# A change to a kernel

A Trainium2 kernel in raw Bass. Each change is traced through the code before it is run; then its result is given, and at the end why.

## The inputs

From the reference program:

~~~python
kernel_name = 'mk_xattn_ffn_d2_seqx_r8_d1ad93'
~~~

The reference program's inputs, by name, type and shape:

~~~text
x: float32 [4, 256, 256]
ctx_1024: float32 [4, 256, 128]
mask_BxS2_bf1: bool [4, 256]
L0_xattn_in_proj_w: float32 [256, 128]
L0_xattn_conv_w: float32 [256, 4]
L0_xattn_conv_b: float32 [256]
L0_xattn_x_proj_w: float32 [40, 256]
L0_xattn_dt_proj_w: float32 [256, 8]
L0_xattn_dt_proj_b: float32 [256]
L0_xattn_A_log: float32 [256, 16]
L0_xattn_D: float32 [256]
L0_ffn_gate_w: float32 [32, 256]
L0_ffn_w_gate_proj: float32 [32, 96, 256]
L0_ffn_w_up_proj: float32 [32, 96, 256]
L0_ffn_w_down_proj: float32 [32, 256, 96]
L1_xattn_Wq: float32 [256, 2048]
L1_xattn_Wk: float32 [128, 1024]
L1_xattn_Wv: float32 [128, 1024]
L1_xattn_Wo: float32 [2048, 256]
L1_ffn_centroids: float32 [16, 256]
L1_ffn_gate_bias: float32 [16]
L1_ffn_wg_s: float32 [256, 256]
L1_ffn_wu_s: float32 [256, 256]
L1_ffn_wd_s: float32 [256, 256]
L1_ffn_wg: float32 [16, 256, 128]
L1_ffn_wu: float32 [16, 256, 128]
L1_ffn_wd: float32 [16, 128, 256]
~~~

## The kernel

This version passes the check below. Parts that the changes do not touch are left out, as marked.

~~~python
from contextlib import ExitStack
import concourse.bass as bass
from concourse import mybir
F32 = mybir.dt.float32
F32R = mybir.dt.float32r
U8 = mybir.dt.uint8
ALU = mybir.AluOpType
ACT = mybir.ActivationFunctionType
AX_X = mybir.AxisListType.X
P = 128
BATCHES, SEQ, WIDTH = 4, 256, 256
TOKENS = BATCHES * SEQ
CHUNKS = TOKENS // P
HALVES = 2
HT = TOKENS // HALVES
HC = CHUNKS // HALVES
HB = BATCHES // HALVES
WH = WIDTH // P
CTX = 128
DI, DS, DC, DR = 256, 16, 4, 8
EH = DI // P
# ... lines 22 to 28 left out
HEADS, KV_HEADS, HD = 16, 8, 128
# ... lines 30 to 39 left out
SPLIT, MORE_SPLIT = 4, 2
# ... lines 41 to 43 left out
WHOLE, PLAIN = 4, 14
PAUSED = (8, 12)
EARLY_ROUTES = 2
LOG_CAP = 60.0
FOLD_RAW = 5
# ... lines 49 to 51 left out
PAIRS = (BLOCKS + 1) // 2
# ... lines 53 to 64 left out
        self.engine, self.sem, self.passed = engine, sem, {}
    def wait_ge(self, name, count):
        if count > self.passed.get(name, 0):
            self.engine.wait_ge(self.sem(name), count)
            self.passed[name] = count
class Chain:
    def __init__(self, waits, name):
        self.waits, self.name, self.count = waits, name, 0
    def step(self, instruction):
        self.count += 1
        instruction.then_inc(self.waits.sem(self.name), 1)
    def settle(self):
        self.waits.wait_ge(self.name, self.count)
# ... lines 78 to 81 left out
def build(nc, x, ctx_t, key_mask, in_proj_t, ssm_small, x_proj_t, dt_proj_t, gate_t, centroids_t, gate_bias,
          ffn0_w, attn_proj_w, attn_out_w, ffn1_w, out):
    stack = ExitStack()
    with stack:
        sem = Signals(nc, stack)
        top, region_of = [(nc.sbuf_base + 63) // 64 * 64], {}
        def place(name, shape, dtype=F32):
            size = 1
            for n in shape[1:]:
                size *= n
            size *= 1 if dtype == U8 else 4
            t = nc.alloc_sbuf_tensor_at(name, shape, dtype, offset=top[0])
            region_of[name] = top[0]
            top[0] += (size + 31) // 32 * 32
            return t
        def split_pair(name, shape):
            return (place(name + "_hi", shape, F32R), place(name + "_lo", shape, F32R))
        identity = place("identity", [P, P])
        x_tok = place("x_tok", [P, CHUNKS, WIDTH])
        ctx_sb = place("ctx_sb", [P, TOKENS])
        in_proj_sb = place("in_proj_sb", [P, DI])
        small_sb = place("small_sb", [P, EH, DC + 3 + DS])
        x_proj_sb = place("x_proj_sb", [P, EH, DR + 2 * DS])
        dt_proj_sb = place("dt_proj_sb", [DR, DI])
        decay = place("decay", [P, EH, DS])
# ... lines 107 to 122 left out
        xt_whole = place("xt_whole", [P, WH, HT])
        acc_sb = place("acc_sb", [P, WH, HT])
        logits = place("logits", [P, HC, E0])
# ... lines 126 to 136 left out
        top[0] = region_of["hidden0_hi"]
        fold_raw = [place(f"fold_raw{i}", [P, PIECE + WO_PIECE]) for i in range(2)]
        assert top[0] <= region_of["route_bc0"]
        top[0] = region_of["xt_hi0"]
        fold_raw += [place(f"fold_raw{i}", [P, PIECE + WO_PIECE]) for i in range(2, FOLD_RAW)]
        assert top[0] <= region_of["xt_whole"]
        top[0] = region_of["route_bc0"]
        fold_t = [place(f"fold_t{i}", [P, PIECE]) for i in range(2)]
        assert top[0] <= end
        top[0] = region_of["w2_hi"]
        fold_sb = [place(f"fold_sb{i}", [P, 2 * WO_PIECE]) for i in range(2)]
        assert top[0] <= region_of["gated0"]
        top[0] = region_of["gated0"]
        ones = place("ones", [P, P])
        dt_row = place("dt_row", [1, DI])
        assert top[0] <= region_of["hidden0_hi"]
# ... lines 153 to 158 stand in the diff
            w_whole.append(place(f"w_whole{i}", [P, PIECE]))
        hidden_whole = []
        for i in range(len(hidden_split)):
            top[0] = region_of[f"hidden{i}_hi"]
            hidden_whole.append(place(f"hidden_whole{i}", [P, HT]))
        top[0] = end
        shared_region = top[0]
        u_sb = place("u_sb", [P, HALVES, EH, HT])
        delta = place("delta", [P, HALVES, EH, HT])
        delta_u = place("delta_u", [P, HALVES, EH, HT])
        z_gate = place("z_gate", [P, CHUNKS, WIDTH])
        x_dbl = place("x_dbl", [DR + 2 * DS, TOKENS])
# ... lines 171 to 188 left out
        top[0] = shared_region
# ... lines 190 to 201 left out
        top[0] = region_of["gated0"]
        q_split = [split_pair(f"q_t{i}", [P, HT]) for i in range(4)]
        assert top[0] <= shared_region
        top[0] = (nc.sbuf_usable_end - 4 * E1 * PIECE) // 32 * 32
# ... lines 206 to 208 left out
        top[0] = region_of["experts"]
        experts_lo = place("experts_lo", [P, E1 * 3, WIDTH], F32R)
        top[0] = region_of["route_bc3"] + 4 * HT - 4 * E1 * 2 * WIDTH
# ... lines 212 to 214 left out
        top[0] = region_of["xt_whole"]
        nothing = place("nothing", [P, WIDTH])
        every = place("every", [P, P])
        earlier = place("earlier", [P, P])
# ... lines 219 to 231 left out
        top[0] = region_of["in_proj_sb"]
        sel_sums = place("sel_sums", [P, HC, E1])
        assert top[0] <= region_of["small_sb"]
        top[0] = attention_end
        slots_in = [place(f"slots_in{i}", [P, 2, WIDTH]) for i in range(3)]
        assert top[0] <= region_of["experts"]
        top[0] = region_of["ctx_hi"]
# ... lines 239 to 243 left out
        top[0] = region_of["mask_bias"]
# ... lines 245 to 247 left out
        top[0] = region_of["scores0"]
        slots_lo = [place(f"slots_lo{i}", [P, WH, 2 * P], F32R) for i in range(2)]
        back = [place(f"back{i}", [P, WIDTH]) for i in range(TOP1 * HC)]
# ... lines 251 to 253 left out
        top[0] = region_of["slots_out2"] + 4 * 2 * WIDTH
        shared_gated.append(place("shared_gated1", [P, HT]))
        assert top[0] <= region_of["scores0"]
        top[0] = region_of["w_raw0"]
# ... lines 258 to 260 left out
        top[0] = max(attention_end, experts_end)
        assert max(scan_end, top[0]) <= nc.sbuf_usable_end, (scan_end, top[0], nc.sbuf_usable_end)
        banks = stack.enter_context(nc.psum_tensor("bank", [P, 8, 512], F32))
        bank = [banks[:, i, :] for i in range(8)]
# ... lines 265 to 274 left out
        conv_w = [small_sb[:, :, j] for j in range(DC)]
        conv_b, skip_d, dt_bias = (small_sb[:, :, DC + j] for j in range(3))
# ... lines 277 to 404 left out
                return ((3, 3), (3, 3), (3, 7), (4, 5))[u - U0]
            return 4 + 2 * (u % 2), 5 + 2 * (u % 2)
        def router_of(k):
# ... lines 408 to 415 stand in the diff
            folded += len(folds_at[n])
        FOLDED = folded
# ... lines 418 to 425 stand in the diff
            at = Waits(e, sem)
            held, misc_taken = {}, [0]
            def take(b, freed):
                if b in held:
                    at.wait_ge(*held[b])
                held[b] = freed
                return bank[b]
            def misc(key, freed, ring=(0, 1)):
# ... lines 434 to 460 stand in the diff
                ps = take(dt_bank(h, c), ("delta", 2 * h + c + 1))
                e.matmul(ps[:, :], dt_row[0:1, c * P:(c + 1) * P],
                         ones[0:1, :].unsqueeze(1).broadcast_to([1, HC, P]), start=True, stop=False)
            def y_sum(h, n):
                tile = read_out[3 if n < 0 else n % 4]
                at.wait_ge(*(("skip", h + 1) if n < 0 else ("read", h * DS + n + 1)))
                for b in range(HB):
                    ps = take(b, ("y_added", 2 * h + b + 1)) if n < 0 else bank[b]
                    for l in range(SEQ // P):
                        for c in range(EH):
# ... lines 471 to 510 left out
            def route_logits_whole():
                at.wait_ge("xt_whole", WH)
# ... lines 513 to 516 left out
                last.then_inc(sem("logits"), 1)
# ... lines 518 to 526 left out
                last.then_inc(sem("logits"), 1)
# ... lines 528 to 605 left out
            def spread_route(u):
                at.wait_ge("route_rows", 1)
                at.wait_ge("consts", 7)
# ... lines 609 to 611 left out
            def count_earlier(k, ring=(0, 1)):
                r = router_of(k)
                at.wait_ge("sel_sums", r - 1)
                at.wait_ge("consts", 17)
# ... lines 616 to 636 left out
            def fold_turn(g):
                raw = fold_raw[g % FOLD_RAW]
                at.wait_ge("consts", 3)
                at.wait_ge(f"ld_fold{g % FOLD_RAW}", 32 * (g // FOLD_RAW + 1))
                for k, (b, n) in enumerate(zip(fold_banks(2 * g), (4, 2))):
                    ps = take(b, ("fold_t", 2 * g + k + 1))
                    for j in range(n):
                        cut = slice((4 * k + j) * P, (4 * k + j + 1) * P)
                        last = e.transpose(ps[:, j * P:(j + 1) * P], raw[:, cut], identity[:, :])
                    last.then_inc(sem("fold_turn"), 1)
            def fold_multiply(g):
                raw, turned = fold_raw[g % FOLD_RAW], fold_t[g % 2]
                at.wait_ge("fold_t", 2 * g + 2)
                b, other = fold_banks(2 * g + 1)
                ps = take(b, ("fold_sb", 2 * g + 1))
                for j in range(GROUP * WH):
                    last = e.matmul(ps[:, j * P:(j + 1) * P], turned[:, j * P:(j + 1) * P], turned[:, 4 * P:5 * P],
                                    start=True, stop=True)
# ... lines 655 to 678 stand in the diff
                    fold(k)
            for k in range(FOLDED, FOLD_STEPS):
                fold(k)
# ... lines 682 to 892 left out
            down(U0 + 3)
        @block.scalar
        def _(e):
# ... lines 896 to 909 stand in the diff
            def activate_delta(h):
                for c in range(EH):
                    at.wait_ge("dt", 2 * h + c + 1)
                    e.activation(delta[:, h, c, :], bank[dt_bank(h, c)][:, :], ACT.Exp).then_inc(sem("dt_exp"), 1)
                    at.wait_ge("dt_exp", 2 * h + c + 1)
                    e.activation(delta[:, h, c, :], delta[:, h, c, :], ACT.Ln, bias=1.0).then_inc(sem("dt_log"), 1)
            def scan_decay(h, n):
                i = h * DS + n
                at.wait_ge("decay_ready", 2)
                at.wait_ge("delta", 2 * h + 2)
# ... lines 920 to 922 left out
                else:
                    at.wait_ge("consts", 12)
# ... lines 925 to 930 left out
                last.then_inc(sem("decay"), 1)
            def normalise_z(h):
                at.wait_ge("shift", h + 1)
                at.wait_ge(f"ld_x{h}", 16)
                for t in range(h * HC, (h + 1) * HC):
                    last = e.activation(z_gate[:, t, :], x_tok[:, t, :], ACT.Identity, bias=z_shift[:, t:t + 1],
                                        scale=rstd[h][:, t - h * HC:t - h * HC + 1])
                last.then_inc(sem("z_norm"), 1)
            def activate_z():
                for b in range(BATCHES):
                    at.wait_ge("z_turn", b + 1)
# ... lines 942 to 948 stand in the diff
                    at.wait_ge("u", 2 * h + c + 1)
                    last = e.activation(read_out[3][:, c, :], u_sb[:, h, c, :], ACT.Copy, scale=skip_d[:, c:c + 1])
                last.then_inc(sem("skip"), 1)
            def round_weights(p):
                if p >= PIECES or p < WHOLE:
                    return
                n = pieces[p].shape[-1]
                r = (p - WHOLE) % RAW
                at.wait_ge(f"ld_raw{r}", 16 * ((p - WHOLE) // RAW + 1))
                if split_slot[p] >= SPLIT:
                    at.wait_ge("y_added", HB)
                elif split_before[p] is None and split_slot[p] < 2:
                    at.wait_ge("down", 2 * split_slot[p] + 2)
                elif split_before[p] is None:
                    for i in range(2):
                        at.wait_ge(f"fold_stored{i}", 16 * KV_HEADS // 2)
# ... lines 965 to 977 left out
            def move_logits(k):
                r = router_of(k)
                n = E0 if r < 2 else E1
                at.wait_ge("logits", r + 1)
# ... lines 982 to 1004 left out
            def normalise_x(k, chunks=range(HC)):
                h = half_of(k)
                at.wait_ge("shift", HALVES + SCALAR_NORMS.index(k) + 1)
                at.wait_ge("x_turn", 2 * (k - 2))
                for j in chunks:
                    last = e.activation(x_norm[:, j, :], x_tok[:, h * HC + j, :], ACT.Identity,
                                        bias=x_shift[:, j:j + 1], scale=rstd[h][:, j:j + 1])
# ... lines 1012 to 1027 left out
            def activate_gate(u):
# ... lines 1029 to 1032 left out
                e.activation(gated_of(u)[:, :], bank[gate_up_banks(u)[0]][:, :], ACT.Silu).then_inc(sem("silu"), 1)
# ... lines 1034 to 1043 left out
                    copy(fold_t[g % 2][:, first:end], bank[b][:, 0:end - first], "fold_t")
            def fold_copy(g):
                at.wait_ge(f"fold_stored{g % 2}", 16 * (g // 2))
# ... lines 1047 to 1080 stand in the diff
                    copy_fold(k)
                if n >= DS - 2:
                    for k in range(2):
# ... lines 1084 to 1087 left out
            for k in range(FOLDED, FOLD_STEPS):
# ... lines 1089 to 1098 left out
            def keep_route(u):
                at.wait_ge("spread", u + 1)
                at.wait_ge("fold", 2 * KV_HEADS)
# ... lines 1102 to 1132 left out
            def round_projected(g, q):
                if g < GROUPS:
                    j = GROUP * g + q
                    at.wait_ge("q", j + 1)
                    at.wait_ge("scores", HB * (j - 3))
# ... lines 1138 to 1148 left out
            def soften(i):
                at.wait_ge("masked", 2 * i + 2)
                at.wait_ge("probs_turn", i - 2)
                for r in range(2):
                    last = e.activation(probs[i % 3][:, r, :], scores_sb[i % 2][:, r, :], ACT.Exp, scale=-1.0,
                                        bias=row_min[i % 2][:, r:r + 1], accum_out=row_sum[i % 3][:, r:r + 1])
# ... lines 1155 to 1254 left out
        def _(e):
            at = Waits(e, sem)
            own = Chain(at, "vector_chain")
            def flat2(t):
# ... lines 1259 to 1278 stand in the diff
                own.settle()
                for j in range(HC):
                    own.step(e.bn_aggr(mean_var[h][:, j, :], stats[h][:, j, :]))
                own.settle()
                e.tensor_scalar(rstd[h][:, :], mean_var[h][:, :, 1], LN_EPS, None, ALU.add).then_inc(sem("var"), 1)
            def normalise_x(k):
# ... lines 1285 to 1290 left out
                for j in range(HC):
                    last = e.tensor_scalar(x_norm[:, j, :], x_tok[:, h * HC + j, :], mean_var[h][:, j, 0:1],
                                           rstd[h][:, j:j + 1], ALU.subtract, ALU.mult)
                last.then_inc(sem("x_norm"), 1)
            def find_x_shift(k):
# ... lines 1296 to 1298 left out
                e.scalar_tensor_tensor(out=x_shift[:, :], in0=mean_var[h][:, :, 0], scalar=-1.0, in1=rstd[h][:, :],
                                       op0=ALU.mult, op1=ALU.mult).then_inc(sem("shift"), 1)
            def find_z_shift(h):
# ... lines 1302 to 1323 stand in the diff
                e.tensor_tensor(drive[i % 2][:, :, :], delta_u[:, h, :, :],
                                b_rows[i % 3][:, :].unsqueeze(1).broadcast_to([P, EH, HT]),
                                ALU.mult).then_inc(sem("drive"), 1)
            def scan_state(h, n):
                i = h * DS + n
                at.wait_ge("decay", i + 1)
# ... lines 1330 to 1332 left out
                e.tensor_tensor_scan(flat2(state[i % 2][:, :, :]), flat2(factor[:, :, :]),
                                     flat2(drive[i % 2][:, :, :]), 0.0, ALU.mult, ALU.add).then_inc(sem("state"), 1)
            def scan_read(h, n):
# ... lines 1336 to 1341 left out
                e.tensor_tensor(read_out[n % 4][:, :, :], state[i % 2][:, :, :],
                                c_rows[i % 3][:, :].unsqueeze(1).broadcast_to([P, EH, HT]),
                                ALU.mult).then_inc(sem("read"), 1)
            def gate_y(h):
                at.wait_ge("y_sum", (h + 1) * (DS + 1))
                for b in range(HB):
                    at.wait_ge("z_gate", h * HB + b + 1)
                    t = h * HC + 2 * b
                    e.tensor_tensor(bank[b][:, :], bank[b][:, :], z_gate[:, t:t + 2, :].rearrange("p t w -> p (t w)"),
                                    ALU.mult).then_inc(sem("y_gated"), 1)
            def add_to_x(t, b, name, count):
                two = x_tok[:, t:t + 2, :].rearrange("p t w -> p (t w)")
                e.tensor_tensor(two, two, bank[b][:, :], ALU.add).then_inc(sem(name), 1)
                at.wait_ge(name, count)
# ... lines 1356 to 1478 left out
                                       op0=ALU.mult, op1=ALU.add).then_inc(sem("base"), 1)
# ... lines 1480 to 1492 left out
            def find_expert_of(k, parts=range(0, BLOCKS, 8)):
# ... lines 1494 to 1507 left out
                late = compared[:, 0:2, :].rearrange("p a n -> p (a n)")[:, 0:2 * PAIRS]
# ... lines 1509 to 1538 left out
            def copy_acc(k):
                at.wait_ge(*finished(k))
                e.tensor_copy(acc_sb[:, 1, :], bank[acc_banks(k)[1]][:, :]).then_inc(sem("acc_copy"), 1)
# ... lines 1542 to 1580 left out
            def multiply_hidden(u):
# ... lines 1582 to 1584 left out
                if plain(u):
                    e.tensor_tensor(h, g, h, ALU.mult).then_inc(sem("mul"), 1)
# ... lines 1587 to 1592 left out
                    e.tensor_tensor(hidden_whole[u % 3][:, :], h, route_bc[route_slot[u]][:, :],
                                    ALU.mult).then_inc(sem("hid"), 1)
                elif routed[u]:
                    e.tensor_tensor(h, g, h, ALU.mult).then_inc(sem("mul"), 1)
                    at.wait_ge("mul", muls[u])
                    at.wait_ge(f"ld_route{route_slot[u]}", route_landed[u])
                    e.tensor_tensor(h, h, route_bc[route_slot[u]][:, :], ALU.mult).then_inc(sem("hid"), 1)
                else:
                    e.scalar_tensor_tensor(out=h, in0=g, scalar=SHARED_RATIO, in1=h, op0=ALU.mult,
                                           op1=ALU.mult).then_inc(sem("hid"), 1)
            def rest_hidden(u):
                if plain(u):
                    return
# ... lines 1606 to 1637 stand in the diff
            add_y(0)
            scan_state(1, 0)
            normalise_x(2)
            scan_read(1, 0)
            scan_state(1, 1)
            scan_drive(1, 2)
# ... lines 1644 to 1655 left out
            for u in range(U0):
# ... lines 1657 to 1663 left out
                if u == U0 - 8:
                    at.wait_ge("ld_late", 64)
                    e.tensor_scalar(mask_bias[:, :, :], mask_u8[:, :, :], 1.0, -MASKED, ALU.subtract,
                                    ALU.mult).then_inc(sem("mask_bias"), 1)
# ... lines 1668 to 1862 left out
        def _(e):
            at = Waits(e, sem)
            own = Chain(at, "gpsimd_chain")
            def scale_norm(h, count):
                at.wait_ge("consts", 3)
                at.wait_ge("var", count)
                e.tensor_tensor(rstd[h][:, :], rstd[h][:, :], half_power[:, :], ALU.pow).then_inc(sem("rstd"), 1)
            def rest_weights(p):
# ... lines 1871 to 1875 left out
                e.tensor_tensor(lo[:, 0:n], w_raw[(p - WHOLE) % RAW][:, 0:n], hi[:, 0:n].bitcast(F32),
                                ALU.subtract).then_inc(sem("w_lo"), 1)
            e.memset(identity[:, :], 0.0).then_inc(sem("consts"), 1)
            at.wait_ge("consts", 1)
            e.affine_select(out=identity[:, :], in_=identity[:, :], compare_op=ALU.not_equal, fill=1.0, base=0,
# ... lines 1881 to 1886 stand in the diff
                            pattern=[[1, EARLY_ROUTES * P]], channel_multiplier=-I0).then_inc(sem("consts"), 1)
            at.wait_ge("consts", 6)
            e.affine_select(out=route_pick[:, :], in_=route_pick[:, :], compare_op=ALU.is_ge, fill=0.0, base=I0 - 1,
                            pattern=[[-1, EARLY_ROUTES * P]], channel_multiplier=I0).then_inc(sem("consts"), 1)
# ... lines 1891 to 1898 left out
            def scan_drive(h, n):
                i = h * DS + n
                at.wait_ge("delta_u", EH * (h + 1))
                at.wait_ge("drive", i)
                at.wait_ge(f"ld_b{i % 3}", 16 * (i // 3 + 1))
                at.wait_ge("state", i - 1)
                at.wait_ge("read", i - 1)
                e.tensor_tensor(drive[i % 2][:, :, :], delta_u[:, h, :, :],
                                b_rows[i % 3][:, :].unsqueeze(1).broadcast_to([P, EH, HT]),
                                ALU.mult).then_inc(sem("drive"), 1)
            for i in range(5):
                e.memset(decay_t[i][:, :, :].rearrange("p c (b s) -> p (c b) s", b=HB)[:, :, 0:1],
# ... lines 1911 to 1918 stand in the diff
            def make_sort_consts():
                at.wait_ge("up", WHOLE)
                e.memset(nothing[:, :], 0.0).then_inc(sem("consts"), 1)
                e.memset(every[:, :], 1.0).then_inc(sem("consts"), 1)
                e.memset(earlier[:, :], 1.0).then_inc(sem("consts"), 1)
                at.wait_ge("consts", 15)
                e.affine_select(out=earlier[:, :], in_=earlier[:, :], compare_op=ALU.is_ge, fill=0.0, base=-1,
                                pattern=[[1, P]], channel_multiplier=-1).then_inc(sem("consts"), 1)
                e.iota(numbers[:, :], pattern=[[1, BLOCKS]], base=1, channel_multiplier=0,
                       allow_small_or_imprecise_dtypes=True).then_inc(sem("consts"), 1)
            def scatter_x(h, i):
# ... lines 1930 to 1932 left out
                at.wait_ge("cleared", 16 * HALVES)
                e.indirect_dma_start(slots_dram[h], bass.IndirectOffsetOnAxis(slot_of_token[h][:, m, j:j + 1], 0),
                                     x_norm[:, j, :], None).then_inc(sem(f"scattered{h}"), 16)
            def gather_outs(h):
                at.wait_ge("routed", h * HC * TOP1)
                for m in (1, 0):
                    for i in range(OUTS):
                        at.wait_ge(f"outs_stored{i}", 16 * (((h + 1) * PAIRS - m - i + OUTS - 1) // OUTS))
                    for j in range(HC):
# ... lines 1942 to 1946 left out
                        ).then_inc(sem(f"back{m}"), 16)
# ... lines 1948 to 1963 left out
            def normalise(i):
# ... lines 1965 to 1971 left out
                e.tensor_tensor(probs[i % 3][:, :, :], probs[i % 3][:, :, :],
                                row_scale[i % 3][:, :].unsqueeze(2).broadcast_to([P, 2, SEQ]),
                                ALU.mult).then_inc(sem("normed"), 1)
# ... lines 1975 to 2001 left out
        def _(e):
            at = Waits(e, sem)
            def load(dst, src, name):
                e.dma_start(dst, src).then_inc(sem(name), 16)
            def fetch(p):
                if p >= PIECES:
                    return
                if p < WHOLE:
                    load(w_whole[p][:, :], pieces[p], f"ld_whole{p}")
                    return
                at.wait_ge("w_lo", nth_split(p) - RAW)
                if U0 <= p < FFN1_PIECES:
                    for i in range(2):
                        at.wait_ge(f"fold_stored{i}", 16 * KV_HEADS // 2)
                r = (p - WHOLE) % RAW
                load(w_raw[r][:, 0:pieces[p].shape[-1]], pieces[p], f"ld_raw{r}")
            def store_bc(h):
                tok = slice(h * HT, (h + 1) * HT)
                at.wait_ge("x_dbl_sb", h + 1)
                e.dma_start(bc_dram[:, tok], x_dbl[DR:, tok]).then_inc(sem("bc_stored"), 16)
# ... lines 2022 to 2037 left out
            def load_fold(g):
                at.wait_ge("fold", 2 * (g - FOLD_RAW + 1))
                load(fold_raw[g % FOLD_RAW][:, 0:PIECE], attn_proj_w[g], f"ld_fold{g % FOLD_RAW}")
                load(fold_raw[g % FOLD_RAW][:, PIECE:], attn_out_w[g], f"ld_fold{g % FOLD_RAW}")
# ... lines 2042 to 2045 left out
            def load_routes(upto, stored):
                while loaded[0] < len(routed_units) and routed_units[loaded[0]] < upto:
# ... lines 2048 to 2057 left out
                    for expert, first, n in route_parts(u):
                        load(route_bc[route_slot[u]][first:first + n, :],
                             rows(route_dram[half][expert:expert + 1, :], n), f"ld_route{route_slot[u]}")
                    loaded[0] += 1
            def store_out(k, pair):
                t = half_of(k) * HC + 2 * pair
                at.wait_ge("added", 2 * (k - 4) + pair + 1)
# ... lines 2065 to 2100 stand in the diff
                    if fold_step.get(2 * g + 1, DS) + 2 == n:
                        store_fold(g)
# ... lines 2103 to 2108 stand in the diff
            store_fold(KV_HEADS - 1)
            load_b(1, 6)
            store_route(2)
# ... lines 2112 to 2114 left out
            fetch(4)
            fetch(5)
# ... lines 2117 to 2128 left out
            def clear_slots(h):
                at.wait_ge("consts", 13)
                e.dma_start(slots_dram[h].rearrange("(b p) w -> p b w", p=P),
                            nothing[:, :].unsqueeze(1).broadcast_to([P, BLOCKS, WIDTH])).then_inc(sem("cleared"), 16)
            def load_expert(x):
                at.wait_ge("y_added", 2 * HALVES)
# ... lines 2135 to 2166 left out
            at.wait_ge("bc_stored", 16 * HALVES)
            for i in range(2):
                at.wait_ge(f"fold_stored{i}", 16 * KV_HEADS // 2)
            at.wait_ge("route_stored", 16 * HALVES)
# ... lines 2171 to 2220 left out
~~~

## The check

Each version is built for the chip and then run in the instruction-level simulator with its race detector on. The run must end, and the outputs must be finite and agree with the reference within bounds. A version can fail by a data race, a semaphore race, a deadlock, NaN or inf, wrong values, a read of memory that it has not written, or a refusal by the build. The simulator fills memory that was never written with NaN and refuses most reads of bytes that still belong to an earlier tile.

## Change 1, to the kernel above

~~~diff
--- before.py
+++ after.py
@@ -153,6 +153,12 @@
         top[0] = region_of["hidden2_lo"]
         route_pick = place("route_pick", [E0, EARLY_ROUTES * P])
         assert max(region_of["fold_raw0"], region_of["fold_raw1"]) + 4 * (PIECE + WO_PIECE) <= region_of["hidden2_lo"]
+        top[0] = region_of["xt_whole"]
+        conv_in = place("conv_in", [P, DC, DI])
+        assert top[0] <= region_of["acc_sb"]
+        conv_rows = place("conv_rows", [DC, DI])
+        conv_pick = place("conv_pick", [DC, DC * P])
+        assert top[0] <= region_of["logits"]
         w_whole = []
         for i in range(WHOLE):
             top[0] = region_of[f"w{i // 2}_{('hi', 'lo')[i % 2]}"]
@@ -408,8 +414,10 @@
             return {2: 0, 3: 1, 6: 2, 7: 3}[k]
         SCALAR_NORMS = (3, 4, 5, 6)
         bank_of = {}
-        FOLD_FROM, FOLD_STEPS = 4, 2 * KV_HEADS
-        FOLD_TWICE = (7, 10, 13)
+        FOLD_FROM, FOLD_STEPS = 5, 2 * KV_HEADS
+        FOLD_TWICE = (7, 9, 11, 13)
+        LATE_U, LATE_DELTA, Z_AT = 0, 3, 5
+        CONV_TURNED, CONV_ROWS, CONV_SPREAD, CONV_SCALED = 1, 2, 2 + DC, 3 + DC
         folds_at, folded = {}, 0
         for n in range(FOLD_FROM, DS):
             folds_at[n] = list(range(folded, folded + (2 if n in FOLD_TWICE else 1)))
@@ -418,8 +426,10 @@
         fold_step = {k: n for n, some in folds_at.items() for k in some}
         def fold_banks(k):
             return (6, 7) if k < FOLDED else (2, 3)
+        def in_bank(c, b):
+            return 3 if c else (2, 1)[b]
         def dt_bank(h, c):
-            return ((7, 0), (6, 1))[h][c]
+            return ((7, 0), (7, 6))[h][c]
         block = stack.enter_context(nc.Block())
         @block.tensor
         def _(e):
@@ -434,27 +444,48 @@
                 b = bank_of[key] = ring[misc_taken[0] % 2]
                 misc_taken[0] += 1
                 return take(b, freed)
-            def project_in(h, c):
+            def project_in(c, b, tokens):
                 at.wait_ge("ld_in_proj", 16)
-                at.wait_ge(f"ld_ctx{h}", 16)
-                ps = take(2 + 2 * h + c, ("conv", 2 * h + c + 1))
-                e.matmul(ps[:, :], in_proj_sb[:, c * P:(c + 1) * P], ctx_sb[:, h * HT:(h + 1) * HT],
+                at.wait_ge("ld_ctx0", 16)
+                ps = take(in_bank(c, b), ("conv", HB if c == 0 else HB + 1))
+                e.matmul(ps[:, tokens], in_proj_sb[:, c * P:(c + 1) * P], ctx_sb[:, tokens],
                          start=True, stop=True).then_inc(sem("proj_in"), 1)
-            def project_x_dbl(h):
+            def turn_conv():
+                at.wait_ge("consts", 3)
+                at.wait_ge("ld_small", 16)
+                for c in range(EH):
+                    last = e.transpose(bank[4][0:DC, c * P:(c + 1) * P], small_sb[:, c, 0:DC], identity[:, :])
+                last.then_inc(sem("conv_in"), CONV_TURNED)
+            def spread_conv(taps):
+                at.wait_ge("conv_in", CONV_ROWS)
+                at.wait_ge("gpsimd_chain", 3)
+                for j in taps:
+                    e.matmul(bank[4 + j // 2][:, j % 2 * DI:(j % 2 + 1) * DI], conv_pick[:, j * P:(j + 1) * P],
+                             conv_rows[:, :], start=True, stop=True).then_inc(sem("conv_in"), 1)
+            def convolve(c):
+                at.wait_ge("conv_in", CONV_SCALED)
+                at.wait_ge("ld_ctx1", 16)
+                ps = take(6 + c, ("u", EH + c + 1))
+                out_of = ps.rearrange("p (b s) -> p b s", b=HB)
+                ctx_of = ctx_sb[:, HT:].rearrange("p (b s) -> p b s", b=HB)
+                for back in range(DC):
+                    last = e.matmul(out_of[:, :, back:], conv_in[:, DC - 1 - back, c * P:(c + 1) * P],
+                                    ctx_of[:, :, :SEQ - back], start=back == 0, stop=back == DC - 1)
+                last.then_inc(sem("conv_in"), 1)
+            def project_x_dbl(h, c):
                 at.wait_ge("ld_proj", 64)
-                ps = take(6, ("x_dbl_sb", h + 1))
-                for c in range(EH):
-                    at.wait_ge("u", 2 * h + c + 1)
-                    last = e.matmul(ps[0:DR + 2 * DS, :], x_proj_sb[:, c, :], u_sb[:, h, c, :],
-                                    start=c == 0, stop=c == EH - 1)
-                last.then_inc(sem("x_dbl"), 1)
-            def project_dt(h):
+                ps = take(6, ("x_dbl_sb", h + 1)) if c == 0 else bank[6]
+                at.wait_ge("u", 2 * h + c + 1)
+                last = e.matmul(ps[0:DR + 2 * DS, :], x_proj_sb[:, c, :], u_sb[:, h, c, :],
+                                start=c == 0, stop=c == EH - 1)
+                if c == EH - 1:
+                    last.then_inc(sem("x_dbl"), 1)
+            def project_dt(h, c):
                 at.wait_ge("ld_proj", 64)
                 at.wait_ge("x_dbl_sb", h + 1)
-                for c in range(EH):
-                    ps = bank[dt_bank(h, c)]
-                    e.matmul(ps[:, :], dt_proj_sb[:, c * P:(c + 1) * P], x_dbl[0:DR, h * HT:(h + 1) * HT],
-                             start=False, stop=True).then_inc(sem("dt"), 1)
+                ps = bank[dt_bank(h, c)]
+                e.matmul(ps[:, :], dt_proj_sb[:, c * P:(c + 1) * P], x_dbl[0:DR, h * HT:(h + 1) * HT],
+                         start=False, stop=True).then_inc(sem("dt"), 1)
             def bias_dt(h, c):
                 at.wait_ge("ld_proj", 64)
                 at.wait_ge("consts", 4)
@@ -655,24 +686,32 @@
                 last.then_inc(sem("fold"), 1)
                 ps = take(other, ("fold_sb", 2 * g + 2))
                 e.matmul(ps[:, :], turned[:, 5 * P:6 * P], raw[:, PIECE:], start=True, stop=True).then_inc(sem("fold"), 1)
-            for c in range(EH):
-                project_in(0, c)
-            for c in range(EH):
-                project_in(1, c)
             def fold(k):
                 (fold_multiply if k % 2 else fold_turn)(k // 2)
-            at.wait_ge("consts", 3)
+            turn_conv()
+            for b in range(HB):
+                project_in(0, b, slice(b * SEQ, (b + 1) * SEQ))
+            project_in(1, 0, slice(0, HT))
+            spread_conv(range(2))
+            project_x_dbl(0, 0)
+            spread_conv(range(2, DC))
+            bias_dt(0, 0)
+            project_x_dbl(0, 1)
+            bias_dt(0, 1)
             for c in range(EH):
-                bias_dt(0, c)
-            project_x_dbl(0)
-            project_dt(0)
-            project_x_dbl(1)
+                project_dt(0, c)
             for c in range(EH):
-                bias_dt(1, c)
-            project_dt(1)
+                convolve(c)
             for n in range(-1, DS):
                 y_sum(0, n)
-                if n == 1:
+                if n == LATE_U:
+                    for c in range(EH):
+                        project_x_dbl(1, c)
+                if n == LATE_DELTA - 1:
+                    for c in range(EH):
+                        bias_dt(1, c)
+                        project_dt(1, c)
+                if n == Z_AT - 1:
                     turn_z(0)
                     turn_z(1)
                 for k in folds_at.get(n, ()):
@@ -896,14 +935,18 @@
             at = Waits(e, sem)
             def copy(out, source, name):
                 e.activation(out, source, ACT.Copy).then_inc(sem(name), 1)
-            def first_tap(h, c):
-                at.wait_ge("proj_in", 2 * h + c + 1)
-                e.activation(u_sb[:, h, c, :], bank[2 + 2 * h + c][:, :], ACT.Copy,
+            def first_tap(c, b, tokens, nth):
+                at.wait_ge("proj_in", nth)
+                e.activation(u_sb[:, 0, c, tokens], bank[in_bank(c, b)][:, tokens], ACT.Copy,
                              scale=conv_w[DC - 1][:, c:c + 1]).then_inc(sem("first_tap"), 1)
             def activate_u(h, c):
-                at.wait_ge("conv", 2 * h + c + 1)
-                e.activation(u_sb[:, h, c, :], u_sb[:, h, c, :], ACT.Silu,
-                             bias=conv_b[:, c:c + 1]).then_inc(sem("u"), 1)
+                if h == 0:
+                    at.wait_ge("conv", HB + c)
+                    source = u_sb[:, 0, c, :]
+                else:
+                    at.wait_ge("conv_in", CONV_SCALED + c + 1)
+                    source = bank[6 + c][:, :]
+                e.activation(u_sb[:, h, c, :], source, ACT.Silu, bias=conv_b[:, c:c + 1]).then_inc(sem("u"), 1)
             def move_x_dbl(h):
                 at.wait_ge("x_dbl", h + 1)
                 copy(x_dbl[:, h * HT:(h + 1) * HT], bank[6][0:DR + 2 * DS, :], "x_dbl_sb")
@@ -942,7 +985,6 @@
                     e.activation(z_gate[:, b * EH:(b + 1) * EH, :].rearrange("p c s -> p (c s)"), bank[6 + b % 2][:, :],
                                  ACT.Silu).then_inc(sem("z_gate"), 1)
             def make_skip(h):
-                at.wait_ge("conv", 2 * HALVES)
                 if h > 0:
                     at.wait_ge("y_sum", DS + 1)
                 for c in range(EH):
@@ -1047,34 +1089,39 @@
                 for k in range(2):
                     at.wait_ge("fold", 2 * g + k + 1)
                     copy(fold_sb[g % 2][:, k * WO_PIECE:(k + 1) * WO_PIECE], bank[fold_banks(2 * g + 1)[k]][:, :], "fold_sb")
+            e.dma_start(ctx_sb[:, 0:HT], ctx_t[:, 0:HT]).then_inc(sem("ld_ctx0"), 16)
             e.preload_act_table_set("silu_and_others")
             at.wait_ge("ld_small", 16)
             def copy_fold(k):
                 (fold_copy if k % 2 else fold_copy_turned)(k // 2)
-            first_tap(0, 0)
-            first_tap(0, 1)
-            first_tap(1, 0)
+            for b in range(HB):
+                first_tap(0, b, slice(b * SEQ, (b + 1) * SEQ), b + 1)
+            first_tap(1, 0, slice(0, HT), HB + 1)
             activate_u(0, 0)
-            first_tap(1, 1)
             activate_u(0, 1)
-            move_x_dbl(0)
-            activate_u(1, 0)
-            activate_u(1, 1)
             e.preload_act_table_set("natural_log_exp_and_others")
             e.activation(decay[:, :, :], a_log, ACT.Exp).then_inc(sem("a_exp"), 1)
             activate_delta(0)
-            move_x_dbl(1)
             for n in range(2):
                 scan_decay(0, n)
-            activate_delta(1)
             make_skip(0)
-            normalise_z(0)
             for n in range(DS):
                 if n + 2 < DS:
                     scan_decay(0, n + 2)
-                if n == 0:
+                if n == LATE_U:
+                    e.preload_act_table_set("silu_and_others")
+                    activate_u(1, 0)
+                    activate_u(1, 1)
+                    e.preload_act_table_set("natural_log_exp_and_others")
+                if n == LATE_U + 1:
+                    normalise_z(0)
+                    move_x_dbl(1)
+                if n == LATE_U + 2:
                     normalise_z(1)
-                if n == 2:
+                if n == LATE_DELTA:
+                    activate_delta(1)
+                if n == Z_AT:
+                    e.preload_act_table_set("silu_and_others")
                     activate_z()
                     e.preload_act_table_set("exp_and_others")
                 for k in folds_at.get(n - 1, ()):
@@ -1259,20 +1306,36 @@
                 return t.rearrange("p a b -> p (a b)")
             def split_rest(out_lo, source, out_hi, name):
                 e.tensor_tensor(out_lo, source, out_hi.bitcast(F32), ALU.subtract).then_inc(sem(name), 1)
-            def convolve(h, c):
-                out = u_sb[:, h, c, :].rearrange("p (b s) -> p b s", b=HB)
-                x_in = bank[2 + 2 * h + c][:, :].rearrange("p (b s) -> p b s", b=HB)
-                at.wait_ge("ld_small", 16)
-                at.wait_ge("first_tap", 2 * h + c + 1)
+            def convolve(c, back, batches):
+                late = u_sb[:, 0, c, :].rearrange("p (b s) -> p b s", b=HB)[:, batches, back:]
+                x_in = bank[in_bank(c, batches.start)][:, :].rearrange("p (b s) -> p b s", b=HB)[:, batches, :SEQ - back]
+                return e.scalar_tensor_tensor(out=late, in0=x_in, scalar=conv_w[DC - 1 - back][:, c:c + 1], in1=late,
+                                              op0=ALU.mult, op1=ALU.add)
+            def convolve_by_batch():
                 for back in range(1, DC):
-                    late = out[:, :, back:]
-                    last = e.scalar_tensor_tensor(out=late, in0=x_in[:, :, :SEQ - back],
-                                                  scalar=conv_w[DC - 1 - back][:, c:c + 1], in1=late,
-                                                  op0=ALU.mult, op1=ALU.add)
+                    for b in range(HB):
+                        at.wait_ge("first_tap", b + 1)
+                        if back > 1:
+                            at.wait_ge("vector_chain", own.count - (HB - 1 if back < DC - 1 else HB - 1 - b))
+                        last = convolve(0, back, slice(b, b + 1))
+                        if back < DC - 1:
+                            own.step(last)
+                        else:
+                            last.then_inc(sem("conv"), 1)
+            def convolve_whole():
+                at.wait_ge("first_tap", HB + 1)
+                for back in range(1, DC):
+                    own.settle()
+                    last = convolve(1, back, slice(0, HB))
                     if back < DC - 1:
                         own.step(last)
-                        own.settle()
                 last.then_inc(sem("conv"), 1)
+            def scale_in_proj():
+                at.wait_ge("conv_in", CONV_SPREAD)
+                at.wait_ge("ld_in_proj", 16)
+                e.tensor_tensor(conv_in[:, :, :], banks[:, 4:6, :].rearrange("p k (j d) -> p (k j) d", j=2),
+                                in_proj_sb[:, :].unsqueeze(1).broadcast_to([P, DC, DI]),
+                                ALU.mult).then_inc(sem("conv_in"), 1)
             def chunk_stats(h, j):
                 own.step(e.bn_stats(stats[h][:, j, :], x_tok[:, h * HC + j, :]))
             def find_variance(h):
@@ -1302,22 +1365,20 @@
                 at.wait_ge("rstd", h + 1)
                 e.scalar_tensor_tensor(out=z_shift[:, h * HC:(h + 1) * HC], in0=mean_var[h][:, :, 0], scalar=-1.0,
                                        in1=rstd[h][:, :], op0=ALU.mult, op1=ALU.mult).then_inc(sem("shift"), 1)
-            def make_delta_u(h):
-                for c in range(EH):
-                    at.wait_ge("dt_log", 2 * h + c + 1)
-                    e.scalar_tensor_tensor(out=delta[:, h, c, :], in0=delta[:, h, c, :], scalar=LOG_CAP,
-                                           in1=bank[dt_bank(h, c)][:, :], op0=ALU.min,
-                                           op1=ALU.max).then_inc(sem("delta"), 1)
-                for c in range(EH):
-                    at.wait_ge("delta", 2 * h + c + 1)
-                    at.wait_ge("u", 2 * h + c + 1)
-                    e.tensor_tensor(delta_u[:, h, c, :], delta[:, h, c, :], u_sb[:, h, c, :],
-                                    ALU.mult).then_inc(sem("delta_u"), 1)
+            def make_delta(h, c):
+                at.wait_ge("dt_log", 2 * h + c + 1)
+                e.scalar_tensor_tensor(out=delta[:, h, c, :], in0=delta[:, h, c, :], scalar=LOG_CAP,
+                                       in1=bank[dt_bank(h, c)][:, :], op0=ALU.min,
+                                       op1=ALU.max).then_inc(sem("delta"), 1)
+            def make_delta_u(h, c):
+                at.wait_ge("delta", 2 * h + c + 1)
+                at.wait_ge("u", 2 * h + c + 1)
+                e.tensor_tensor(delta_u[:, h, c, :], delta[:, h, c, :], u_sb[:, h, c, :],
+                                ALU.mult).then_inc(sem("delta_u"), 1)
             def scan_drive(h, n):
                 if n >= DS:
                     return
                 i = h * DS + n
-                at.wait_ge("conv", 2 * HALVES)
                 at.wait_ge("delta_u", EH * (h + 1))
                 at.wait_ge(f"ld_b{i % 3}", 16 * (i // 3 + 1))
                 at.wait_ge("state", i - 1)
@@ -1606,32 +1667,44 @@
                 hi, lo = hidden_of(u)
                 at.wait_ge("hid_hi", nth_pair(u))
                 split_rest(lo[:, :], bank[gate_up_banks(u)[1]][:, :], hi[:, :], "hid_lo")
-            for c in range(EH):
-                convolve(0, c)
-            for c in range(EH):
-                convolve(1, c)
+            at.wait_ge("conv_in", CONV_TURNED)
+            e.tensor_copy(conv_rows[:, :], bank[4][0:DC, 0:DI]).then_inc(sem("conv_in"), 1)
+            at.wait_ge("ld_small", 16)
+            convolve_by_batch()
+            convolve_whole()
             at.wait_ge("ld_x0", 16)
             for j in range(HC):
                 chunk_stats(0, j)
             find_variance(0)
-            at.wait_ge("conv", 2 * HALVES)
+            at.wait_ge("x_dbl", 1)
+            e.tensor_copy(x_dbl[:, 0:HT], bank[6][0:DR + 2 * DS, :]).then_inc(sem("x_dbl_sb"), 1)
+            scale_in_proj()
+            at.wait_ge("a_exp", 1)
+            e.tensor_scalar(decay[:, :, :], decay[:, :, :], -1.0, None, ALU.mult).then_inc(sem("decay_ready"), 1)
+            at.wait_ge("conv", HB + 1)
+            at.wait_ge("conv_in", CONV_SCALED)
             e.memset(banks[:, 2:6, :].rearrange("p k (b s) -> p (k b) s", b=HB)[:, :, 0:1],
                      0.0).then_inc(sem("decay_ready"), 1)
             at.wait_ge("ld_x1", 16)
-            for j in range(HC):
+            for j in range(2):
                 chunk_stats(1, j)
-            find_variance(1)
-            at.wait_ge("a_exp", 1)
-            e.tensor_scalar(decay[:, :, :], decay[:, :, :], -1.0, None, ALU.mult).then_inc(sem("decay_ready"), 1)
-            find_z_shift(0)
-            make_delta_u(0)
+            make_delta(0, 0)
+            chunk_stats(1, 2)
+            make_delta(0, 1)
+            make_delta_u(0, 1)
             scan_drive(0, 0)
-            find_z_shift(1)
+            chunk_stats(1, 3)
             for n in range(DS):
                 scan_state(0, n)
+                if n == 0:
+                    find_variance(1)
+                    find_z_shift(0)
+                if n in (LATE_DELTA + 1, LATE_DELTA + 2):
+                    make_delta(1, n - LATE_DELTA - 1)
+                    make_delta_u(1, n - LATE_DELTA - 1)
                 scan_read(0, n)
                 if n == 0:
-                    make_delta_u(1)
+                    find_z_shift(1)
             at.wait_ge("drive", DS + 1)
             scan_drive(1, 1)
             gate_y(0)
@@ -1881,6 +1954,13 @@
                             pattern=[[-1, P]], channel_multiplier=1).then_inc(sem("consts"), 1)
             e.memset(half_power[:, :], -0.5).then_inc(sem("consts"), 1)
             e.memset(ones[:, :], 1.0).then_inc(sem("consts"), 1)
+            own.step(e.memset(conv_pick[:, :], 1.0))
+            own.settle()
+            own.step(e.affine_select(out=conv_pick[:, :], in_=conv_pick[:, :], compare_op=ALU.is_ge, fill=0.0, base=0,
+                                     pattern=[[1, DC * P]], channel_multiplier=-P))
+            own.settle()
+            own.step(e.affine_select(out=conv_pick[:, :], in_=conv_pick[:, :], compare_op=ALU.is_ge, fill=0.0, base=P - 1,
+                                     pattern=[[-1, DC * P]], channel_multiplier=P))
             e.memset(route_pick[:, :], 1.0).then_inc(sem("consts"), 1)
             at.wait_ge("consts", 5)
             e.affine_select(out=route_pick[:, :], in_=route_pick[:, :], compare_op=ALU.is_ge, fill=0.0, base=0,
@@ -1911,8 +1991,13 @@
                          0.0).then_inc(sem("consts"), 1)
             split_gates()
             scale_norm(0, 1)
+            at.wait_ge("delta", 1)
+            at.wait_ge("u", 1)
+            e.tensor_tensor(delta_u[:, 0, 0, :], delta[:, 0, 0, :], u_sb[:, 0, 0, :],
+                            ALU.mult).then_inc(sem("delta_u"), 1)
+            scan_drive(0, 1)
             scale_norm(1, 2)
-            for n in range(1, DS):
+            for n in range(2, DS):
                 scan_drive(0, n)
             scan_drive(1, 0)
             scale_norm(0, 3)
@@ -2065,36 +2150,37 @@
                 at.wait_ge("routed", (k - 8) * TOP1 * HC + HC + 2 * pair + 2)
                 e.dma_start(out_dram[:, t:t + 2, :], x_tok[:, t:t + 2, :]).then_inc(sem("out_stored"), 16)
             load(in_proj_sb[:, :], in_proj_t, "ld_in_proj")
-            for h in range(HALVES):
-                load(ctx_sb[:, h * HT:(h + 1) * HT], ctx_t[:, h * HT:(h + 1) * HT], f"ld_ctx{h}")
             load(small_sb[:, :, :], ssm_small, "ld_small")
+            load(x_proj_sb[:, :, :], x_proj_t, "ld_proj")
+            load(dt_proj_sb[:, :], dt_proj_t, "ld_proj")
             for c in range(EH):
                 e.dma_start(dt_row[0:1, c * P:(c + 1) * P], ssm_small[:, c, DC + 2:DC + 3].rearrange("p a -> a p"),
                             allow_slow_non_contiguous=True).then_inc(sem("ld_proj"), 16)
             for h in range(HALVES):
                 load(x_tok[:, h * HC:(h + 1) * HC, :], x_dram[:, h * HC:(h + 1) * HC, :], f"ld_x{h}")
-            load(x_proj_sb[:, :, :], x_proj_t, "ld_proj")
-            load(dt_proj_sb[:, :], dt_proj_t, "ld_proj")
+                if h == 0:
+                    load(ctx_sb[:, HT:], ctx_t[:, HT:], "ld_ctx1")
             load(gate_raw[:, :, :], gate_t, "ld_late")
             load(cent_raw[:, :, :], centroids_t, "ld_late")
             load(bias_bc[:, :], rows(gate_bias, P), "ld_late")
             load(mask_u8[:, :, :].rearrange("p b s -> p (b s)"), rows(key_mask, P), "ld_late")
-            for g in range(2):
-                load_fold(g)
             store_bc(0)
             for n in range(3):
                 load_b(0, n)
                 load_c(0, n)
+                if n < 2:
+                    load_fold(n)
             load_b(0, 3)
-            store_bc(1)
             for n in range(DS):
                 if n > 0:
                     load_b(*divmod(n + 3, DS))
                 load_c(*divmod(n + 3, DS))
-                if n < SPLIT:
-                    fetch(n)
+                if n == LATE_U + 2:
+                    store_bc(1)
                 if n + 2 < FOLD_RAW:
                     load_fold(n + 2)
+                if 0 <= n - FOLD_RAW + 1 < 2:
+                    fetch(n - FOLD_RAW + 1)
                 for g in range(KV_HEADS):
                     if g >= FOLD_RAW and fold_step[2 * (g - FOLD_RAW) + 1] + 1 == n:
                         load_fold(g)
@@ -2103,6 +2189,8 @@
             load_b(1, 3)
             load_b(1, 4)
             load_c(1, 3)
+            for p in range(2, WHOLE):
+                fetch(p)
             store_fold(KV_HEADS - 2)
             load_b(1, 5)
             load_c(1, 4)
~~~

### Trace

**Step 1. The diff in order.**
- Placement: `conv_in` [128,4,256] at `xt_whole`; `conv_rows` and `conv_pick` after it.
- Schedule constants: `FOLD_FROM`, `FOLD_TWICE`, `LATE_U`, `LATE_DELTA`, `Z_AT` and the `conv_in` counts.
- Banks: `in_bank` gives 2, 1, 3; `dt_bank(1, c)` becomes 7, 6.
- Tensor engine: `project_in` covers half 0 only; `turn_conv`, `spread_conv`, `convolve` are new; `project_x_dbl` and `project_dt` go per column block; new order.
- Scalar: `first_tap` per batch, `activate_u` with two sources, ctx load, tables, late half 1; `make_skip` loses its `conv` wait.
- Vector: `convolve_by_batch`, `convolve_whole`, `scale_in_proj`, `make_delta` and `make_delta_u` split, x_dbl copy of half 0; `scan_drive` loses its `conv` wait.
- GpSimd: `conv_pick` built; one `delta_u`; `scan_drive(0, 1)` early.
- Sync: loads reordered, `store_bc(1)` at n = 2, `fetch` later.

**Step 2. Space.** `conv_in` takes 4·256·4 = 4096 bytes, exactly the 2·512·4 of `xt_whole`. `conv_rows` (1024) plus `conv_pick` (2048) make 3072 of the 4096 in `acc_sb`. Both asserts hold. The third batch of `fold_raw` ends at or before `xt_whole` by its own assert. Of the printed later users of these bytes, `nothing`, `every` and `earlier` wait on `up`. Aliases placed in omitted lines cannot be seen.

**Step 3. The `conv_in` semaphore.** `turn_conv` adds 1. The vector copy waits 1 and makes 2. `spread_conv` waits 2; four matmuls make 6 = `CONV_SPREAD`. `scale_in_proj` waits 6 and makes 7 = `CONV_SCALED`. `convolve(0)` waits 7 and makes 8; `convolve(1)` makes 9. `activate_u(1, c)` waits 7+c+1 = 8, 9. Every increment is ordered behind the one before, so no threshold can be met by a different one.

**Step 4. Values of the new convolution.** The transpose turns `small_sb[:, c, 0:DC]` into rows 0–3 of bank 4, columns c·128. `conv_pick` keeps x − 128p ≥ 0 and 127 − x + 128p ≥ 0, so row p is one on its own block. A K = 4 matmul for tap j therefore spreads `conv_rows[j]` to all partitions; j = 0..3 land at banks 4, 4, 5, 5, columns 0 or 256. Each has `start=True`; the second clears the first's bits but not its data, and nothing accumulates there, so this is harmless under the Trainium skill's page "PSUM — Partial Sum Buffer". `scale_in_proj` gives in_proj[p,d]·w[j,d], with one PSUM and one SBUF input. `convolve` uses tap 3−back against `ctx_of[:, :, :SEQ - back]` written at `back:`. Back 0 covers the whole bank with start, and backs 1–3 add to written columns. The batch split keeps tokens from crossing b. The values agree with the old taps.

**Step 5. Who writes `conv_pick` before its read?** Three `own.step` calls on GpSimd, settled between; the reader waits `gpsimd_chain` 3. Earlier printed GpSimd code uses `consts`, not the chain, and consts numbering is untouched.

**Step 6. The half-0 vector chain.** Back 1: b = 0 makes count 1, b = 1 makes 2. Back 2, b = 0 waits 2−1 = 1, its predecessor; makes 3. b = 1 waits 3−1 = 2; makes 4. Back 3: b = 0 waits 4−1 = 3; b = 1 waits 4−0 = 4. Each is the right predecessor. `conv` gets 2, then `convolve_whole` settles 4, 5, 6 and makes 3. `activate_u(0, 0)` waits 2 and `activate_u(0, 1)` waits 3: right. Can Scalar and Vector meet in one bank? Vector on bank 2 waits `first_tap` 1 while Scalar is on bank 1, then bank 3; they are disjoint, because `in_bank` gives batch 1 its own bank.

**Step 7. Bank ownership at the start.** Bank 6: x_dbl half 0 is held to `x_dbl_sb` 1, which `convolve(0)` awaits. Bank 7: `bias_dt(0, 0)` holds to `delta` 1, awaited by `convolve(1)`. Bank 0 holds to `delta` 2 and bank 1 to `conv` 2; `y_sum(0, -1)` takes both. The memset of banks 2–5 follows `conv` 3 and `conv_in` 7, and `scan_decay` waits `decay_ready` 2. Interleaving `project_x_dbl(0, 0)` and `(0, 1)` with work in banks 4, 5, 7 leaves bank 6's group alone.

**Step 8. Does the opening deadlock?** Tensor reaches `project_x_dbl(0, 1)` after `u` 2, which needs `conv` 3 only. Vector then copies x_dbl and scales; its `conv_in` 6 was made before `project_x_dbl(0, 1)`. `project_dt` needs `x_dbl_sb` 1, Scalar makes `dt_log`, Vector makes `delta` 1 and 2. GpSimd waits `delta` 1 and `u` 1, and makes one `delta_u`; Vector makes the other. Both are needed for the 2 that `scan_drive(0, 0)` awaits; half 1's increments come only at n = 4 and 5. `scan_drive(0, 1)` needs `drive` 1, Vector's. No cycle. What `split_gates` waits for stands in omitted lines.

**Step 9. Half 1.** Scalar n = 0 awaits `conv_in` 8 and 9, available before `y_sum`. Tensor n = 0, after `read` 1, makes `x_dbl` 2. Scalar n = 1 makes `x_dbl_sb` 2, ordered behind Vector's 1 by bank 6. Tensor n = 2 takes bank 7 (`u` 4) and bank 6 (`x_dbl_sb` 2), and makes `dt` 3, 4. Scalar n = 3 issues decay 5, then `activate_delta(1)`. Vector makes `delta` 3 at n = 4 and 4 at n = 5, where decay 6 is already issued. `z_shift`: `find_variance(1)` at Vector n = 0 gives `var` 2, and GpSimd reaches `scale_norm(1, 2)` after `scan_drive(0, 1)`. `find_z_shift(1)` stands after `scan_read(0, 0)`, so `read` 1 is not held back.

**Step 10. Z and folds.** Tensor n = 4 calls `turn_z`; banks 6 and 7 should free at `delta` 4 and 3. Scalar reaches `activate_z` at n = 5 after decay 7. Tensor has finished `y_sum(0, 4)` by then, so Vector is not starved of `read_out` slots up to n = 8. Folds: 5:[0], 6:[1], 7:[2,3], 8:[4], 9:[5,6], 10:[7], 11:[8,9], 12:[10], 13:[11,12], 14:[13], 15:[14]; `FOLDED` stays 15. In-loop stores fall at n = 8, 9, 11, 12, 13, 15 for g = 0..5; g = 6 and 7 are stored afterwards, as the explicit calls expect. Reloads 5, 6, 7 fall at n = 7, 8, 10.

**Step 11. DMA and removed waits.** `ld_proj` still gets four DMAs, 64. `store_bc(1)` comes before the first half-1 `load_b` at n = 13. `fetch` covers 0, 1 at n = 4, 5 and 2, 3 after the loop: all four. The dropped `conv` waits in `scan_drive` (same engine, already past) and `make_skip` (covered by `u`) lose nothing visible. The Silu and log or exp tables are reloaded around each switch. `dt_row` and `ones` are read until n = 2, while printed `gated0` users come with the gate units.

**Step 12. Weighing.** No printed line yields a fault. The riskiest new access is `convolve(1)` overwriting bank 7 after the half-0 dt value; `take(6 + c, ...)` on the held `("delta", 1)` closes it. What remains is unseen aliasing of `xt_whole`/`acc_sb` and unseen waits of `scan_decay` or `turn_z`. The forecast is a pass.

Verdict before the run: it passes the check (chance of passing: 77 in 100).

### Result

The version passed the check. It also gave the right result on a Trainium2 chip.

## Why change 1 passed

A near version failed with a data race:

~~~text
PsumBankConflict: PSUM bank conflict (core 0): Activation READ(bank) and the earlier PE WRITE(bank) both use PSUM bank 2, partitions 0-31, and nothing orders them: the earlier instruction is PE instruction #4 and engine Activation is only synchronized with PE instructions through #3.
Prior Instruction I-267 :  PE Matmult out=[dt.float32@bank_set+1280:[[4096, 128], [1, 256]]] in=[dt.float32@ctx_sb_51_set+256:[[1024, 128], [1, 256]], dt.float32@in_proj_sb_52_set:[[256, 128], [1, 128]]] start_tensor_calc=True stop_tensor_calc=True tile_size=(128, 128) tile_position=(0, 0)  update:S[proj_in]++1
[cut]
~~~

From that version to this one (the hunks that bear on the fault; 2 others are left out):

~~~diff
--- before.py
+++ after.py
@@ -427,4 +427,6 @@
         def fold_banks(k):
             return (6, 7) if k < FOLDED else (2, 3)
+        def in_bank(c, b):
+            return 3 if c else (2, 1)[b]
         def dt_bank(h, c):
             return ((7, 0), (7, 6))[h][c]
@@ -443,8 +445,9 @@
                 misc_taken[0] += 1
                 return take(b, freed)
-            def project_in(c, tokens):
+            def project_in(c, b, tokens):
                 at.wait_ge("ld_in_proj", 16)
                 at.wait_ge("ld_ctx0", 16)
-                e.matmul(bank[2 + c][:, tokens], in_proj_sb[:, c * P:(c + 1) * P], ctx_sb[:, tokens],
+                ps = take(in_bank(c, b), ("conv", HB if c == 0 else HB + 1))
+                e.matmul(ps[:, tokens], in_proj_sb[:, c * P:(c + 1) * P], ctx_sb[:, tokens],
                          start=True, stop=True).then_inc(sem("proj_in"), 1)
             def turn_conv():
@@ -933,7 +936,7 @@
             def copy(out, source, name):
                 e.activation(out, source, ACT.Copy).then_inc(sem(name), 1)
-            def first_tap(c, tokens, nth):
+            def first_tap(c, b, tokens, nth):
                 at.wait_ge("proj_in", nth)
-                e.activation(u_sb[:, 0, c, tokens], bank[2 + c][:, tokens], ACT.Copy,
+                e.activation(u_sb[:, 0, c, tokens], bank[in_bank(c, b)][:, tokens], ACT.Copy,
                              scale=conv_w[DC - 1][:, c:c + 1]).then_inc(sem("first_tap"), 1)
             def activate_u(h, c):
@@ -1306,5 +1309,5 @@
             def convolve(c, back, batches):
                 late = u_sb[:, 0, c, :].rearrange("p (b s) -> p b s", b=HB)[:, batches, back:]
-                x_in = bank[2 + c][:, :].rearrange("p (b s) -> p b s", b=HB)[:, batches, :SEQ - back]
+                x_in = bank[in_bank(c, batches.start)][:, :].rearrange("p (b s) -> p b s", b=HB)[:, batches, :SEQ - back]
                 return e.scalar_tensor_tensor(out=late, in0=x_in, scalar=conv_w[DC - 1 - back][:, c:c + 1], in1=late,
                                               op0=ALU.mult, op1=ALU.add)
~~~

The version holds because the two batches of column block 0 no longer share a bank. `return 3 if c else (2, 1)[b]` sends batch 0 to bank 2 and batch 1 to bank 1, so Scalar's read of batch 0, released by `at.wait_ge("proj_in", nth)` with nth = 1, meets no later Tensor write in bank 2. The same line keeps Vector's taps for batch 0 apart from it.

In the near version `bank[2 + c][:, tokens]` put both batches in bank 2. The message shows it: the prior Matmult writes at `bank_set+1280`, which is 2·512 + 256, the second half of bank 2. `turn_conv` is PE #1 and #2, batch 0 is #3 and batch 1 is #4. Activation was synchronized through #3 only. The columns differ, the bank does not.

The deciding rule comes from the message, and the Trainium skill's page "PSUM — Partial Sum Buffer" agrees: a TensorE write and a ScalarE read in one bank × quadrant collide even at disjoint columns. On a chip it reports `PSUM_COLLISION` and wrong data for such a pair; the near version on a chip is not run. The reuse of bank 1 is guarded by the hold `("conv", HB)`.

The trace in hindsight. The forecast was right. Step 6 came nearest to the deciding point: it names the line "`in_bank` gives batch 1 its own bank", but tests only Scalar against Vector. The pair that fails without it is Tensor's write of batch 1 against Scalar's read of batch 0, which no step tests.

Step 12 ranks `convolve(1)` on bank 7 as riskiest; the near run shows it was the batch split.

Step 9, "4 at n = 5, where decay 6 is already issued": Scalar issues decay 6 after `activate_delta(1)`, and Vector's wait on `dt_log` does not cover it; decay 5 is the one issued before.

Step 2's "third batch of `fold_raw`" is the second: the code places `range(2)` and then `range(2, FOLD_RAW)`. Step 7 counts bank 4 in the interleaving, but `spread_conv(range(2))` stands before `project_x_dbl(0, 0)`; only work in banks 5 and 7 falls between the two calls.

Steps 2, 8 and 12 leave aliases and waits in left-out lines open; the passing run settles them for this version.

To carry over. When a matmul is split so that another engine may read the first part early, check that the parts lie in different PSUM banks or quadrants, that the reader's semaphore count also covers the later write, or that the later write waits for that read; disjoint columns of one bank × quadrant do not suffice.
